# Two-pass adjacency propagation with layer norm and a guarded second stage

A Trainium2 kernel in raw Bass, and a series of changes to it. Each change is traced through the code, then its result is given.

The kernel streams the adjacency matrix in units of two row tiles by 512 columns through 23 SBUF slots, with the sync queue reloading a slot once its unit has been used, scanned and turned. For each of 10 column blocks the tensor engine sums `rows_in` against 20 units into `block_bank[c % 2]`; the vector engine turns those sums into `col_half`, `spread_block` spreads them over all partitions, and the scalar engine copies them into `col_sum`. `multiply_round` then multiplies `col_sum` with the turned adjacency blocks in three rounds per block, and the vector engine adds the rounds into `h_sum`. Layer norm and output follow from `h_sum`, while a runtime `flag` made from the units' square sums decides whether the message-passing branch runs. Counting semaphores between the engines order the hand-overs of slots, banks and buffers.

## The inputs

The reference program's inputs, by name, type and shape:

~~~text
x: float32 [5120, 64]
adj: float32 [5120, 5120]
L0_gnn_W_u: float32 [64, 64]
L0_gnn_diag_u: float32 [2048]
L0_gnn_par_u: float32 [2]
L0_gnn_W_i: float32 [64, 64]
L0_gnn_diag_i: float32 [3072]
L0_gnn_par_i: float32 [2]
L0_gnn_ln_gamma: float32 [64]
L0_gnn_ln_beta: float32 [64]
L1_gnn_W: float32 [64, 64]
L1_gnn_Theta: float32 [64, 64]
L1_gnn_Wq: float32 [64, 64]
L1_gnn_bq: float32 [64]
L1_gnn_Wv: float32 [64, 64]
L1_gnn_bv: float32 [64]
~~~

## The kernel

This version passes the check below. Parts that the changes do not touch are left out, as marked.

~~~python
import math
from contextlib import ExitStack
import concourse.bass as bass
from concourse import mybir
def adjacency_layers_kernel(nc, x, adj, w_ui, diag, par, gamma, beta,
                            w_qv, w_q, theta, b_q, b_v, out):
    f32 = mybir.dt.float32
    bf16 = mybir.dt.bfloat16
    i32 = mybir.dt.int32
    ALU = mybir.AluOpType
    ACT = mybir.ActivationFunctionType
    X = mybir.AxisListType.X
    P = 128
    N, D = x.shape
    T = N // P
    USER_TILES = 2048 // P
    CH = 512
    LN_EPS = 1e-5
    DEG_EPS = 1e-6
    SCALE = float(D) ** -0.5
    ROUNDS = 2
    THETA = [0.000244 + (1.0 - math.exp(-0.1 * it)) * (0.0003 - 0.000244) for it in range(ROUNDS)]
    CB = 512
    NB = N // CB
    KB = CB // 32
    UT = 2
    UPB = T // UT
    UNITS = NB * UPB
    SLOTS = 23
    SLOT = UT * CB
    ROUND_TILES = (16, 16, 8)
    ROUND_FIRST = (0, 16, 32)
    RPB = len(ROUND_TILES)
    NR = NB * RPB
    TURNED = KB * 16 * 32
    GT = 8
    LGROUPS = T // GT
    BOUND = 0.2
    assert math.exp(BOUND + 0.01) < THETA[0] * (N - math.sqrt(N * NB) * BOUND) and THETA[0] <= min(THETA)
    LIMIT = BOUND * BOUND
    BANKS = N // (2 * CH)
    HALF = N // 2
    RING = 4
    QUADS = 4
    QCOLS = N // QUADS
    BLOCKS = QCOLS // 32
    CUTS = 4
    BPT = BLOCKS // CUTS
    GROUP = 512
    GROUPS = N // GROUP
    TPG = GROUP // P
    RSUB = GROUP // 32
    pruned = nc.dram_tensor("pruned_adjacency", [N, N], f32, kind="Internal").ap()
    ctx = ExitStack()
    with ctx:
        def sb(name, shape, dt=f32):
            return ctx.enter_context(nc.sbuf_tensor(name, shape, dt))
        def sem(name):
            return ctx.enter_context(nc.semaphore(name))
        POOLED = SLOTS * SLOT + 2 * TURNED + N
# ... lines 61 to 67 left out
        X_SLOT, LN_SLOT = 16, 0
        x_all = pooled[:, SLOT * X_SLOT:SLOT * X_SLOT + T * D].rearrange("p (t d) -> p t d", d=D)
        def ln_buffer(i):
            a = SLOT * LN_SLOT + GT * D * i
            return pooled[:, a:a + GT * D].rearrange("p (t d) -> p t d", d=D)
# ... lines 73 to 122 left out
        def carve(width, parts=P):
            carved[0] += width
            return carved_from[0:parts, carved[0] - width:carved[0]]
# ... lines 126 to 150 left out
        pair = [ctx.enter_context(nc.psum_tensor(f"pair{b}", [P, 2 * CH], f32)) for b in range(4)]
# ... lines 152 to 246 left out
        block = ctx.enter_context(nc.Block())
        def half(h):
            return slice(D * h, D * h + D)
        def quadrant(a):
            return slice(32 * a, 32 * a + 32)
        def tiles_of_unit(v):
            first = UT * (v % UPB)
            return slice(first, first + UT)
        def round_of_tile(t):
            return 0 if t < 16 else 1 if t < 32 else 2
        def units_through(g):
            return (g // RPB) * UPB + (ROUND_FIRST[g % RPB] + ROUND_TILES[g % RPB]) // UT
        def turned_of(g):
            nt = ROUND_TILES[g % RPB]
            return turned_flat[g % 2][:, 0:KB * nt * 32].rearrange("p (b t r) -> p b t r", b=KB, t=nt)
        def h_of(j):
            at, nt = ROUND_FIRST[j] * P, ROUND_TILES[j]
            return h_sum[:, at:at + nt * P].rearrange("p (t a r) -> p a t r", a=QUADS, t=nt)
        def pair_bank(k):
            return bank[k % 2]
        def xw_bank(k, odd):
            to = (bank[2:4] if k % 2 == 0 else bank[6:8])[odd]
            return to[:, 0:GT // 2 * D].rearrange("p (t d) -> p t d", d=D)
        def group_tiles(k):
            return slice(GT * k, GT * k + GT)
        def over_row(ap):
            return ap.unsqueeze(2).to_broadcast([P, GT, D])
        def edges_may_survive(eng):
            eng.wait_ge(flag_made, 1)
            return eng.value_load(flag[0:1, 0:1], min_val=0, max_val=1)
        def turned_block(t, b):
            return turned[t][:, CH * b:CH * b + CH]
        def load_rows(sp, src, call, it):
            for s in range(RING):
                n = it * RING + s
                sp.wait_ge(rows_used, n + (call * T + 1))
                sp.dma_start(ring[s][:, :], src[bass.ds(n * P, P), :]).then_inc(rows_loaded[s], 16)
        def stage_rows(act, call, it):
            for s in range(RING):
                n = it * RING + s
                act.wait_ge(rows_used, n + (call * T + 1))
                act.copy(staged[s][:, :], rows_in[:, bass.ds(n, 1), :]).then_inc(tile_staged, 1)
        def multiply_rows(pe, call, it):
            for s in range(RING):
                n = it * RING + s
                pe.wait_ge(rows_loaded[s], (call * (T // RING) + it + 1) * 16)
                pe.wait_ge(tile_staged, n + (call * T + 1))
                for b in range(BANKS):
                    for h in range(2):
                        mm = pe.matmul(bank[b][half(h), :], staged[s][:, :],
                                       ring[s][:, HALF * h + CH * b:HALF * h + CH * b + CH],
                                       start=False, stop=False, skip_group_check=True)
                mm.then_inc(rows_used, 1)
        def clear_sums(pe):
            for b in range(BANKS):
                for h in range(2):
                    mm = pe.matmul(bank[b][half(h), :], zeros[:, 0:D], zeros[:, :],
                                   start=True, stop=False, skip_group_check=True)
        def copy_cols(act, h):
            to = cols_t.rearrange("p (b a c) -> p a b c", a=QUADS, b=BLOCKS)
            for b in range(BANKS):
                first, last = (HALF * h + b * CH) // 32, (HALF * h + (b + 1) * CH) // 32
                for a in range(2 * h, 2 * h + 2):
                    lo, hi = max(first, a * BLOCKS), min(last, (a + 1) * BLOCKS)
                    if lo < hi:
                        at = bank[b][half(h), 32 * (lo - first):32 * (hi - first)]
                        copied = act.copy(to[:, a, lo - a * BLOCKS:hi - a * BLOCKS, :],
                                          at.rearrange("p (b c) -> p b c", c=32))
            copied.then_inc(cols_copied, 1)
        def turn_cols(pe, b, to):
            for j in range(8):
                c0 = P * (8 * b + j)
                mm = pe.transpose(to[:, D * j:D * j + D], cols_t[:, c0:c0 + P], ident[half(0), half(0)])
            mm.then_inc(cols_turned, 1)
        def load_tile(sp, src, slot, g, q, signal):
            dst = ring[slot][:, :].rearrange("p (R k) -> p R k", R=RSUB)
            width = BPT * 32
            for a in range(QUADS):
                c0 = QCOLS * a + q * width
                piece_of = src[bass.ds(g * GROUP, GROUP), c0:c0 + width]
                sp.dma_start(dst[quadrant(a), :, :],
                             piece_of.rearrange("(R r) k -> r R k", r=32)).then_inc(signal, 16)
        def load_tiles(sp, src, l, it, units):
            for u in units:
                sp.wait_ge(halves_turned, (it * (2 * CUTS) + (l * GROUPS * CUTS + (u + 1))) * 2)
                load_tile(sp, src, u % RING, it * 2 + u // CUTS, u % CUTS, tiles_loaded[u % RING])
        def turn_tile(slot, to):
            tile = ring[slot][:, :].rearrange("p (R b c) -> p R b c", R=RSUB, b=BPT)
            flat = to[:, :].rearrange("p (b R r) -> p R b r", b=BPT, R=RSUB)
            for lo in (0, BPT // 2):
                nc.vector.transpose(flat[:, :, lo:lo + BPT // 2, :],
                                    tile[:, :, lo:lo + BPT // 2, :]).then_inc(halves_turned, 1)
        def turn_tiles(dve, l, it, units):
            for u in units:
                dve.wait_ge(tiles_loaded[u % RING], (it * 2 + (l * GROUPS + (u // RING + 1))) * 64)
                dve.wait_ge(tiles_used, it * (2 * CUTS) + (l * GROUPS * CUTS + (u + 1)))
                turn_tile(u % RING, turned[u % 2])
        def multiply_tile(pe, n, k, q):
            for j in range(BPT):
                if j % (BPT // 2) == 0:
                    pe.wait_ge(halves_turned, (n + RING) * 2 + (1 if j == 0 else 2))
                mm = pe.matmul(sum_bank[k][half(j % 2), :], cols[:, q * BPT + j, :],
                               turned_block(q % 2, j), start=(q == 0 and j < 2),
                               stop=(q == CUTS - 1 and j >= BPT - 2))
            mm.then_inc(tiles_used, 1)
        def close_group(pe, count, k, nat, closing):
            pe.wait_ge(sums_copied, count + 1)
            pe.wait_ge(nat_read, count + 1)
            for t in range(TPG):
                mm = pe.matmul(nat_bank[nat][:, D * t:D * t + D], sums[k][:, P * t:P * t + P],
                               closing, start=True, stop=True)
            mm.then_inc(nat_ready, 1)
        def multiply_tiles(pe, l, it, closing, units=range(2 * CUTS)):
            for u in units:
                k, q = u // CUTS, u % CUTS
                multiply_tile(pe, it * (2 * CUTS) + (l * GROUPS * CUTS + u), k, q)
                if q == CUTS - 1:
                    close_group(pe, it * 2 + (l * GROUPS + k), k, k, closing)
        def copy_sums(copy, k):
            copy(sums[k][:, :], sum_bank[k][:, :]).then_inc(sums_copied, 1)
        LN_STEPS = 6
        def sum_squares(act):
            for t in range(TPG):
                last = nc.scalar.activation(ln_y[:, t, :], ln_c[:, t, :], ACT.Square,
                                            accum_out=ln_sum[:, t:t + 1])
            last.then_inc(ln_sums, 1)
        def store_group(eng, g, src, signal):
            eng.dma_start(out.rearrange("(g t p) d -> g p t d", p=P, t=TPG)[bass.ds(g, 1)].squeeze(0),
                          src[:, :, :]).then_inc(signal, 16)
        def spread(ap):
            return ap.unsqueeze(2).to_broadcast([P, TPG, D])
        SUMS1, STEPS1 = 2, LN_STEPS
        class Steps:
            def __init__(self, pool, base):
                self.pool, self.base, self.done = pool, base, 0
            def wait(self):
                self.done += 1
                self.pool.wait_ge(ln_steps, self.base + self.done)
            def __call__(self, to, a, b, op):
                nc.gpsimd.tensor_tensor(to, a, b, op).then_inc(ln_steps, 1)
                self.wait()
        def layer_norm(pool, step, src, sums_base, dst, stored):
# ... lines 389 to 398 left out
        STAGES = 9
        PROJECT, EDGES, ATTEND, COMPRESS, TURN_XN, PRUNE, NODES, GATHER, SCATTER = range(STAGES)
        SHARERS = 4
        CHUNKS = N // CH
        def meet(eng, l, stage):
            eng.drain().then_inc(gate, 1)
            eng.wait_ge(gate, (l * STAGES + (stage + 1)) * SHARERS)
            eng.sem_inc(passed, 1)
        def sp_score_rows(sp, l, k):
            with sp.Fori(0, T) as i:
                n = (l * 2 + k) * T + i
                sp.dma_start(h_rows[:, :], adj[bass.ds(i * P, P), :]).then_inc(h_loaded, 16)
                if k == 1:
                    sp.wait_ge(pruned_made, l * T + i + 1)
                    sp.dma_start(pruned[bass.ds(i * P, P), :], logits[:, :]).then_inc(pruned_stored, 16)
                sp.wait_ge(row_folded, n + 1)
                sp.sem_inc(passed, 1)
# ... lines 416 to 442 left out
        def pe_score_rows(pe, l, k):
            moving = edge_t if k == 0 else xt_all
            with pe.Fori(0, T) as i:
                n = (l * 2 + k) * T + i
                pe.wait_ge(row_staged, n + 1)
                for c in range(CHUNKS):
                    if c >= 4:
                        pe.wait_ge(chunk_masked, n * CHUNKS + (c - 3))
                    pe.matmul(bank[c % 4][:, :], xt_tile[:, :], moving[:, CH * c:CH * c + CH],
                              start=True, stop=True).then_inc(chunk_scored, 1)
                if k == 0:
                    pe.wait_ge(recip_ready, n + 1)
# ... lines 455 to 457 left out
                else:
                    pe.wait_ge(pruned_made, l * T + i + 1)
                    for b in range(BLOCKS):
                        for a in range(QUADS):
                            c0 = QCOLS * a + 32 * b
                            mm = pe.matmul(bank[4][32 * a:32 * a + 32, b:b + 1], logits[:, c0:c0 + 32],
                                           ones[:, 0:1], start=True, stop=True)
                mm.then_inc(row_folded, 1)
        def act_score_rows(act, l, k):
            with act.Fori(0, T) as i:
                n = (l * 2 + k) * T + i
                act.wait_ge(max_ready, n + 1)
                nc.scalar.activation(logits[:, :], logits[:, :], ACT.Exp, bias=neg_max[:, :],
                                     accum_out=part_sum[:, :]).then_inc(exp_ready, 1)
        def dve_score_rows(dve, l, k):
            with dve.Fori(0, T) as i:
# ... lines 474 to 481 left out
                dve.wait_ge(chunk_masked, (n + 1) * CHUNKS)
                nc.vector.tensor_reduce(neg_max[:, :], logits[:, :], X, ALU.max, negate=True).then_inc(max_ready, 1)
                dve.wait_ge(exp_ready, n + 1)
                nc.vector.reciprocal(recip[:, :], part_sum[:, :]).then_inc(recip_ready, 1)
# ... lines 486 to 505 left out
        def node_chain(engine, l, stage):
            count, before = [0], 0 if stage == COMPRESS else COMPRESS_STEPS
            def step(who, make):
                if who is engine:
                    if count[0]:
                        engine.wait_ge(node_steps, l * (COMPRESS_STEPS + NODES_STEPS) + (before + count[0]))
                    make().then_inc(node_steps, 1)
                count[0] += 1
            v, a, p = nc.vector, nc.scalar, nc.tensor
            def tiles_of(ap):
                return ap.unsqueeze(2).to_broadcast([P, T, D])
            def sum_squares_of(src, dst):
                step(v, lambda: v.tensor_tensor(tmp, src, src, ALU.mult))
                step(v, lambda: v.tensor_reduce(dst, tmp, X, ALU.add))
                step(v, lambda: v.tensor_scalar(dst, dst, 1e-16, None, ALU.max))
            def softmax_mask(z, e, mask):
                step(v, lambda: v.tensor_reduce(part[:, :], z, X, ALU.max))
                step(v, lambda: v.tensor_scalar(diagonal[:, :], ident[:, :], part[:, :], None, ALU.mult))
                step(p, lambda: p.matmul(bank[0][:, 0:P], ones[:, :], diagonal[:, :], start=True, stop=True))
                step(v, lambda: v.tensor_reduce(neg_max[:, :], bank[0][:, 0:P], X, ALU.max, negate=True))
                step(a, lambda: a.activation(e, z, ACT.Exp, bias=neg_max[:, :], accum_out=part_sum[:, :]))
                step(p, lambda: p.matmul(bank[1][:, 0:1], ones[:, :], part_sum[:, :], start=True, stop=True))
                step(v, lambda: v.reciprocal(recip[:, :], bank[1][:, 0:1]))
                step(v, lambda: v.tensor_scalar(mask, e, recip[:, :], threshold[:, :], ALU.mult, ALU.is_ge))
            if stage == COMPRESS:
# ... lines 531 to 538 left out
                step(a, lambda: a.activation(feat_mag[:, :], node_a[:, :], ACT.Sqrt))
                step(v, lambda: v.tensor_scalar(node_a[:, :], feat_mag[:, :], 1e-8, None, ALU.max))
                step(v, lambda: v.reciprocal(node_b[:, :], node_a[:, :]))
                step(v, lambda: v.tensor_tensor(rows_in[:, :, :], x_cur[:, :, :], tiles_of(node_b[:, :]), ALU.mult))
            else:
                step(v, lambda: v.tensor_tensor(node_a[:, :], conn[:, :], feat_mag[:, :], ALU.mult))
                softmax_mask(node_a[:, :], node_b[:, :], node_c[:, :])
                step(v, lambda: v.tensor_scalar(node_a[:, :], conn[:, :], 0.0, None, ALU.is_gt))
                step(v, lambda: v.tensor_tensor(node_c[:, :], node_c[:, :], node_a[:, :], ALU.mult))
                step(v, lambda: v.tensor_tensor(node_c[:, :], node_c[:, :], comp_mask[:, :], ALU.mult))
                step(v, lambda: v.tensor_scalar(node_a[:, :], conn[:, :], DEG_EPS, None, ALU.max))
                step(a, lambda: a.activation(node_b[:, :], node_a[:, :], ACT.Sqrt))
                step(v, lambda: v.reciprocal(dv[:, :], node_b[:, :]))
                step(v, lambda: v.tensor_tensor(node_c[:, :], node_c[:, :], dv[:, :], ALU.mult))
                step(v, lambda: v.tensor_tensor(rows_in[:, :, :], xw_all[:, :, :], tiles_of(node_c[:, :]), ALU.mult))
                step(v, lambda: v.tensor_scalar(edge_deg[:, :], edge_deg[:, :], DEG_EPS, None, ALU.max))
                step(v, lambda: v.reciprocal(node_a[:, :], edge_deg[:, :]))
            assert count[0] == (COMPRESS_STEPS if stage == COMPRESS else NODES_STEPS)
        COMPRESS_STEPS, NODES_STEPS = 22, 19
        def pe_turn_x(pe, l, k):
            with pe.Fori(0, T) as i:
                n = (l * 2 + k) * T + i
                pe.wait_ge(x_staged, n + 1)
                pe.transpose(bank[0][:, 0:P], x_pad[:, :], ident[:, :]).then_inc(x_turned, 1)
                if k == 0:
                    pe.wait_ge(xt_ready, n + 1)
                    pe.matmul(bank[1][:, 0:2 * D], xt_tile[:, :], w_qv_sb[:, :], start=True, stop=True)
                    pe.matmul(bank[2][0:D, 0:P], w_q_sb[:, :], xt_tile[:, :],
                              start=True, stop=True).then_inc(projected, 1)
        def message_pe(pe):
            pe.sem_inc(rows_used, RING)
# ... lines 570 to 600 left out
        def act_turn_x(act, l, k):
            with act.Fori(0, T) as i:
                n = (l * 2 + k) * T + i
                act.wait_ge(x_turned, n + 1)
                if k == 0:
                    act.copy(xt_tile[:, :], bank[0][0:D, 0:P]).then_inc(xt_ready, 1)
                    act.wait_ge(projected, l * T + i + 1)
                    nc.scalar.activation(xt_all[:, bass.ds(i * P, P)], bank[2][0:D, 0:P], ACT.Identity,
                                         bias=b_q_sb[:, :]).then_inc(q_kept, 1)
                else:
                    act.copy(xt_all[:, bass.ds(i * P, P)], bank[0][0:D, 0:P]).then_inc(xt_ready, 1)
        def message_act(act):
            with act.Fori(0, ROUNDS) as l:
# ... lines 614 to 619 left out
                for b in range(BANKS):
                    for h in range(2):
                        c0 = HALF * h + CH * b
                        act.copy(edge_t[:, c0:c0 + CH], bank[b][half(h), :])
                meet(act, l, ATTEND)
                act_score_rows(act, l, 0)
# ... lines 626 to 640 left out
                with act.Fori(0, GROUPS // 2) as it:
                    for k in range(2):
                        act.wait_ge(tiles_used, (it * 2 + (l * GROUPS + (k + 1))) * CUTS + 2)
                        copy_sums(act.copy, k)
            meet(act, ROUNDS, PROJECT)
            act.wait_ge(msg_added, 1)
# ... lines 647 to 657 left out
        def dve_turn_x(dve, l, k):
            src = x_cur if k == 0 else rows_in
            with dve.Fori(0, T) as i:
                n = (l * 2 + k) * T + i
                nc.vector.tensor_copy(x_pad[:, 0:D], src[:, bass.ds(i, 1), :].squeeze(1)).then_inc(x_staged, 1)
                if k == 0:
                    m = l * T + i + 1
                    dve.wait_ge(projected, m)
                    nc.vector.tensor_copy(xw_all[:, bass.ds(i, 1), :].squeeze(1), bank[1][:, 0:D])
                    nc.vector.tensor_tensor(rows_in[:, bass.ds(i, 1), :].squeeze(1), bank[1][:, D:2 * D],
                                            b_v_sb[:, :], ALU.add).then_inc(row_kept, 1)
                    dve.wait_ge(q_kept, m)
                    dve.wait_ge(row_kept, m)
                else:
                    dve.wait_ge(xt_ready, n + 1)
        def message_dve(dve):
# ... lines 674 to 685 left out
            with dve.Fori(0, ROUNDS) as l:
# ... lines 687 to 711 left out
                with dve.Fori(0, GROUPS // 2) as it:
                    for k in range(2):
# ... lines 714 to 720 left out
                        nc.vector.tensor_scalar(x_cur[:, bass.ds(g * TPG, TPG), :], ln_c[:, :, :], 0.0, None,
                                                ALU.max).then_inc(msg_kept, 1)
                        dve.wait_ge(msg_kept, g + (l * GROUPS + 1))
            meet(dve, ROUNDS, PROJECT)
            nc.vector.tensor_tensor(x_cur[:, :, :], x_cur[:, :, :], x_all[:, :, :], ALU.add).then_inc(msg_added, 1)
        def message_pool(pool):
            pool.sem_inc(ln_stored, 16)
            pool.wait_ge(gate, (ROUNDS * STAGES + 1) * SHARERS)
            with pool.Fori(0, GROUPS) as g:
                step = Steps(pool, g * STEPS1)
                layer_norm(pool, step, ln_h, g * SUMS1, ln_out, (g + 1) * 16)
        @block.sync
        def _(sp):
# ... lines 734 to 737 left out
            for v in range(UNITS):
                s, t0, c0 = v % SLOTS, tiles_of_unit(v).start, CB * (v // UPB)
                if v >= SLOTS:
                    sp.wait_ge(unit_used, v - SLOTS + 1)
                    sp.wait_ge(unit_scanned, v - SLOTS + 1)
                    sp.wait_ge(unit_turned, v - SLOTS + 1)
                piece_of = adj[P * t0:P * (t0 + UT), c0:c0 + CB]
                sp.dma_start(slots[s].rearrange("p (t k) -> p t k", t=UT),
                             piece_of.rearrange("(t p) k -> p t k", p=P)).then_inc(unit_loaded[s], 16)
            before_last = (NB - 1) * UPB
            assert all(v < before_last for v in range(UNITS - SLOTS, UNITS) if X_SLOT <= v % SLOTS < X_SLOT + 3)
            sp.wait_ge(unit_used, before_last)
# ... lines 750 to 761 left out
        def _(pool):
            for tile, value in ((ident, 0.0), (mod32, 0.0), (center, 0.0), (spread_cols[0], 0.0), (spread_cols[1], 0.0),
                                (minus_half, -0.5), (inv_d, 1.0 / D), (neg_inv_d, -1.0 / D), (eps_tile, LN_EPS)):
                nc.gpsimd.memset(tile[:, :], value).then_inc(cleared, 1)
            pool.wait_ge(cleared, 9)
            nc.gpsimd.affine_select(out=ident[:, :], in_=ident[:, :], compare_op=ALU.not_equal, fill=1.0,
                                    base=0, pattern=[[-1, P]], channel_multiplier=1).then_inc(ident_made, 1)
            for i, k in enumerate(range(-3, 4)):
# ... lines 770 to 774 left out
            for q in range(QUADS):
                if q:
                    pool.wait_ge(spread_made, q)
                nc.gpsimd.tensor_copy(spread_cols[q % 2][quadrant(q), :],
                                      mod32[quadrant(q), :]).then_inc(spread_made, 1)
            pool.wait_ge(spread_made, QUADS)
# ... lines 781 to 789 left out
            for h in range(2):
                nc.gpsimd.tensor_scalar(center_t[:, half(h)], ident[half(0), half(0)], -1.0 / D, None,
                                        ALU.add).then_inc(center_made, 1)
            pool.wait_ge(x_summed, 1)
# ... lines 794 to 804 left out
            def root_c(k):
                pool.wait_ge(var_made, k + 1)
                nc.gpsimd.tensor_tensor(rstd[:, group_tiles(k)], var[:, group_tiles(k)], minus_half[:, :],
                                        ALU.pow).then_inc(rstd_made, 1)
            def root_y(k):
                pool.wait_ge(y_var_made, k + 1)
                nc.gpsimd.tensor_tensor(scale[:, group_tiles(k)], y_var[:, group_tiles(k)], minus_half[:, :],
                                        ALU.pow).then_inc(scale_made, 1)
            def root_x1(k):
                pool.wait_ge(y_summed, k + 1)
                nc.gpsimd.tensor_scalar(y_eps[:, group_tiles(k)], y_sum[:, group_tiles(k)], 1.0 / D, LN_EPS,
                                        ALU.mult, ALU.add).then_inc(x1_steps, 1)
                pool.wait_ge(x1_steps, 2 * k + 1)
                nc.gpsimd.tensor_tensor(x1_rstd[:, group_tiles(k)], y_eps[:, group_tiles(k)], minus_half[:, :],
                                        ALU.pow).then_inc(x1_steps, 1)
# ... lines 820 to 831 left out
                root_x1(k)
            with pool.If(edges_may_survive(pool) > 0):
                message_pool(pool)
        @block.scalar
        def _(act):
            act.dma_start(par_sb[:, :], par.partition_broadcast(P)).then_inc(scales_in, 16)
            act.dma_start(diag_sb[:, :], diag).then_inc(scales_in, 16)
            for h in range(2):
                act.dma_start(w_ui_sb[half(h), :], w_ui).then_inc(weights_in, 16)
            act.dma_start(gamma_sb[:, :], gamma).then_inc(norm_in, 16)
            act.dma_start(beta_sb[:, :], beta.partition_broadcast(P)).then_inc(norm_in, 16)
            for k in range(LGROUPS):
                act.wait_ge(pairs_turned, k + 1)
                act.copy(xt_pairs[:, CH * k:CH * k + CH], pair_bank(k)).then_inc(pairs_copied, 1)
            def scan(v):
                act.wait_ge(unit_loaded[v % SLOTS], 16 * (v // SLOTS + 1))
                if v >= 2:
                    act.wait_ge(unit_scanned, v - 1)
                nc.scalar.activation(scratch[v % 2][:, :], slots[v % SLOTS], ACT.Square,
                                     accum_out=square_sum[:, v:v + 1]).then_inc(unit_scanned, 1)
            def keep_cols(c):
                act.wait_ge(cols_spread, c + 1)
                if c >= 2:
                    act.wait_ge(round_done, RPB * (c - 1))
                for k in range(2):
                    kept = act.copy(col_sum[c % 2][:, :, 32 * k:32 * k + 32],
                                    spread_bank[k].rearrange("p (b i) -> p b i", b=KB))
                kept.then_inc(cols_kept, 1)
            for c in range(NB):
                for i in range(UPB):
                    scan(c * UPB + i)
                    if c == 0 and i == 15:
                        act.wait_ge(gamma_turned, 1)
                        act.copy(center[:, D:2 * D], bank[6][:, 0:D]).then_inc(center_kept, 1)
                    if c >= 1 and i == 1:
                        keep_cols(c - 1)
            keep_cols(NB - 1)
            def square_c(k):
                act.wait_ge(nat_made, k + 1)
                nc.scalar.activation(c_sq[k % 2][:, :, :], nat_pair[k % 2][:, :, 0:D],
                                     ACT.Square).then_inc(c_squared, 1)
            def square_y(k):
                act.wait_ge(y_made, k + 1)
                nc.scalar.activation(y_sq[k % 2][:, :, :], x_all[:, group_tiles(k), :],
                                     ACT.Square).then_inc(y_squared, 1)
            square_c(0)
            square_c(1)
            square_y(0)
            square_y(1)
            act.wait_ge(c_summed, 2)
            square_c(2)
# ... lines 883 to 893 left out
        def _(dve):
# ... lines 895 to 901 left out
            for k in range(LGROUPS):
                dve.wait_ge(x_loaded[k], 16)
                dve.wait_ge(xw_done, k + 1)
                for odd in range(2):
                    tiles = slice(GT * k + odd, GT * k + GT, 2)
                    scaled = nc.vector.tensor_tensor(rows_in[:, tiles, :], xw_bank(k, odd),
                                                     diag_sb[:, tiles].unsqueeze(2).to_broadcast([P, GT // 2, D]),
                                                     ALU.mult)
                scaled.then_inc(e_scaled, 1)
                dve.wait_ge(e_scaled, k + 1)
                nc.vector.tensor_tensor(rows_in[:, group_tiles(k), :], rows_in[:, group_tiles(k), :],
                                        x_first[:, group_tiles(k), :], ALU.add).then_inc(e_made, 1)
            dve.wait_ge(norm_in, 16 * 2)
            dve.wait_ge(center_made, 5)
            nc.vector.tensor_scalar(center_g, center_t[:, 0:D], gamma_sb[:, :], None, ALU.mult).then_inc(gamma_made, 1)
            nc.vector.tensor_reduce(beta_sum[:, :], beta_sb[:, :], X, ALU.add).then_inc(beta_steps, 1)
            dve.wait_ge(beta_steps, 1)
            nc.vector.tensor_scalar(beta_sum[:, :], beta_sum[:, :], 1.0 / D, None, ALU.mult).then_inc(beta_steps, 1)
            dve.wait_ge(beta_steps, 2)
            nc.vector.tensor_scalar(beta_sb[:, :], beta_sb[:, :], beta_sum[:, :], None,
                                    ALU.subtract).then_inc(beta_steps, 1)
            def turn_unit(g, i):
                v = units_through(g) - ROUND_TILES[g % RPB] // UT + i
                dve.wait_ge(unit_loaded[v % SLOTS], 16 * (v // SLOTS + 1))
                if g >= 2 and i == 0:
                    dve.wait_ge(round_done, g - 1)
                to = turned_of(g)[:, :, UT * i:UT * i + UT, :].rearrange("p b t r -> p t b r")
                nc.vector.transpose(to, slots[v % SLOTS].rearrange("p (t b r) -> p t b r", t=UT, b=KB)
                                    ).then_inc(unit_turned, 1)
            def turn_half(c):
                dve.wait_ge(unit_used, UPB * (c + 1))
                if c == 0:
                    dve.wait_ge(spread_made, QUADS)
                    dve.wait_ge(gamma_turned, 1)
                else:
                    dve.wait_ge(cols_spread, c)
                nc.vector.transpose(col_half[:, :], block_bank[c % 2]).then_inc(halves_turned_b, 1)
            def add_round(g):
                j, w = g % RPB, 32 * ROUND_TILES[g % RPB]
                dve.wait_ge(round_done, g + 1)
                if g >= RPB:
                    dve.wait_ge(round_added, g - RPB + 1)
                for a in range(QUADS):
                    to = h_of(j)[:, a, :, :]
                    share = round_bank[a][:, 0:w].rearrange("p (t r) -> p t r", r=32)
                    if g < RPB:
                        added = nc.vector.tensor_copy(to, share)
                    else:
                        added = nc.vector.tensor_tensor(to, to, share, ALU.add)
                added.then_inc(round_added, 1)
            dve.wait_ge(e_made, LGROUPS)
            for g in range(2):
                for i in range(ROUND_TILES[g] // UT):
                    turn_unit(g, i)
            turn_half(0)
            for g in range(NR - 2):
                if g == NR - 3:
                    dve.wait_ge(x_again, 16)
                    nc.vector.tensor_reduce(x_sum[:, :], x_all[:, :, :], X, ALU.add).then_inc(x_summed, 1)
                add_round(g)
                for i in range(ROUND_TILES[(g + 2) % RPB] // UT):
                    if (g + 2) % RPB == 0 and i == 2:
                        turn_half((g + 2) // RPB)
                    turn_unit(g + 2, i)
            dve.wait_ge(unit_scanned, UNITS)
            nc.vector.tensor_reduce(part_max[:, :], square_sum[:, :], X, ALU.max).then_inc(max_found, 1)
            dve.wait_ge(max_found, 2)
            nc.vector.tensor_reduce(all_max[0:1, :], block_bank[0][0:1, 0:P], X, ALU.max).then_inc(max_found, 1)
            dve.wait_ge(max_found, 3)
            nc.vector.tensor_scalar(flag[0:1, :], all_max[0:1, :], LIMIT, None, ALU.is_ge).then_inc(flag_made, 1)
            add_round(NR - 2)
            def sum_c(k):
                dve.wait_ge(c_squared, k + 1)
                tiles = group_tiles(k)
                nc.vector.tensor_reduce(c_sum[:, tiles], c_sq[k % 2][:, :, :], X, ALU.add).then_inc(c_summed, 1)
                dve.wait_ge(c_summed, k + 1)
                nc.vector.tensor_scalar(var[:, tiles], c_sum[:, tiles], 1.0 / D, LN_EPS,
                                        ALU.mult, ALU.add).then_inc(var_made, 1)
            def make_y(k):
                tiles = group_tiles(k)
                dve.wait_ge(rstd_made, k + 1)
                nc.vector.tensor_tensor(ln_t[k % 2][:, :, :], nat_pair[k % 2][:, :, D:2 * D],
                                        over_row(rstd[:, tiles]), ALU.mult).then_inc(t_made, 1)
                dve.wait_ge(t_made, k + 1)
                dve.wait_ge(x_steps, 1 + 3 * (k + 1))
                nc.vector.tensor_tensor(x_all[:, tiles, :], x_all[:, tiles, :], ln_t[k % 2][:, :, :],
                                        ALU.add).then_inc(y_made, 1)
            def sum_y(k):
                tiles = group_tiles(k)
                dve.wait_ge(y_squared, k + 1)
                nc.vector.tensor_reduce(y_sum[:, tiles], y_sq[k % 2][:, :, :], X, ALU.add).then_inc(y_summed, 1)
                dve.wait_ge(y_summed, k + 1)
                nc.vector.tensor_scalar(y_var[:, tiles], y_sum[:, tiles], (1.0 + LN_EPS) / D, LN_EPS * LN_EPS,
                                        ALU.mult, ALU.add).then_inc(y_var_made, 1)
            def make_out(k):
                tiles = group_tiles(k)
                dve.wait_ge(scale_made, k + 1)
                if k >= 2:
                    dve.wait_ge(out_stored[k % 2], 16 * (k // 2))
                nc.vector.tensor_tensor(ln_o[k % 2][:, :, :], x_all[:, tiles, :], over_row(scale[:, tiles]),
                                        ALU.mult).then_inc(out_made, 1)
# ... lines 1003 to 1026 left out
        def _(pe):
            def turn_pairs(k):
                pe.wait_ge(x_loaded[k], 16)
                if k >= 2:
                    pe.wait_ge(pairs_copied, k - 1)
                for j in range(GT // 2):
                    t = GT * k + 2 * j
                    mm = pe.transpose(pair_bank(k)[:, P * j:P * j + P],
                                      x_first[:, t:t + 2, :].rearrange("p t d -> p (t d)"), ident[:, :])
                mm.then_inc(pairs_turned, 1)
            def multiply_x(k):
                pe.wait_ge(pairs_copied, k + 1)
                if k >= 2:
                    pe.wait_ge(e_scaled, k - 1)
                for t in range(GT * k, GT * k + GT):
                    odd, w = t % 2, 0 if t < USER_TILES else 1
                    mm = pe.matmul(xw_bank(k, odd)[:, t % GT // 2, :], xt_pairs[half(odd), P * (t // 2):P * (t // 2) + P],
                                   w_ui_sb[half(odd), D * w:D * w + D], start=True, stop=True)
                mm.then_inc(xw_done, 1)
            def multiply_unit(v):
                c, i, s = v // UPB, v % UPB, v % SLOTS
                pe.wait_ge(unit_loaded[s], 16 * (v // SLOTS + 1))
                if i == 0 and c >= 2:
                    pe.wait_ge(halves_turned_b, c - 1)
                for k in range(UT):
                    mm = pe.matmul(block_bank[c % 2][half(k), :], rows_in[:, UT * i + k, :],
                                   slots[s][:, CB * k:CB * k + CB], start=(i == 0), stop=(i == UPB - 1))
                mm.then_inc(unit_used, 1)
            def spread_block(c):
                pe.wait_ge(halves_turned_b, c + 1)
                if c == 0:
                    pe.wait_ge(center_kept, 1)
                else:
                    pe.wait_ge(cols_kept, c)
                for k in range(2):
                    mm = pe.matmul(spread_bank[k], spread_cols[k][:, :], col_half[:, :], start=True, stop=True)
                mm.then_inc(cols_spread, 1)
            def multiply_round(g):
                w, to = 32 * ROUND_TILES[g % RPB], turned_of(g)
                pe.wait_ge(unit_turned, units_through(g))
                if g % RPB == 0:
                    pe.wait_ge(cols_kept, g // RPB + 1)
                if g:
                    pe.wait_ge(round_added, g)
                for b in range(KB):
                    for a in range(QUADS):
                        mm = pe.matmul(round_bank[a][half(b % 2), 0:w],
                                       col_sum[g // RPB % 2][quadrant(a), b, :],
                                       to[quadrant(a), b, :, :].rearrange("p t r -> p (t r)"),
                                       start=(b < 2), stop=(b >= KB - 2))
                mm.then_inc(round_done, 1)
            def close_tiles(k):
                pe.wait_ge(round_added, NR - RPB + round_of_tile(GT * k) + 1)
                if k >= 2:
                    pe.wait_ge(t_made, k - 1)
                for i in range(GT):
                    t = GT * k + i
                    mm = pe.matmul(nat_pair[k % 2][:, i, :], h_sum[:, P * t:P * t + P], center[:, :],
                                   start=True, stop=True)
                mm.then_inc(nat_made, 1)
            pe.wait_ge(ident_made, 1)
            turn_pairs(0)
            turn_pairs(1)
            pe.wait_ge(weights_in, 16 * 2)
            multiply_x(0)
            for k in range(LGROUPS):
                if k + 2 < LGROUPS:
                    turn_pairs(k + 2)
                if k + 1 < LGROUPS:
                    multiply_x(k + 1)
                pe.wait_ge(e_made, k + 1)
                for v in range(GT // UT * k, GT // UT * (k + 1)):
                    multiply_unit(v)
                if k == LGROUPS - 2:
                    pe.wait_ge(gamma_made, 1)
                    pe.matmul(bank[6][:, 0:D], center_t, center_g, start=True, stop=True).then_inc(gamma_turned, 1)
            for g in range(NR):
                c, j = g // RPB, g % RPB
                ahead = [(c + 1) * UPB + t // UT for t in range(ROUND_FIRST[j], ROUND_FIRST[j] + ROUND_TILES[j], UT)
                         if c + 1 < NB]
                first = 2 if c == 0 else 0
                if j == 0:
                    for v in ahead[:first]:
                        multiply_unit(v)
                    spread_block(c)
                for v in ahead[first if j == 0 else 0:]:
                    multiply_unit(v)
                multiply_round(g)
                if g == NR - 3:
                    pe.wait_ge(max_found, 1)
                    pe.matmul(block_bank[0][0:1, 0:P], part_max[:, :], ident[:, :],
                              start=True, stop=True).then_inc(max_found, 1)
                if g == NR - 2:
                    pe.wait_ge(flag_made, 1)
                    close_tiles(0)
                    close_tiles(1)
            for k in range(2, LGROUPS):
                close_tiles(k)
            with pe.If(edges_may_survive(pe) > 0):
                message_pe(pe)
_INS = ("x", "adj", "w_ui", "diag", "par", "gamma", "beta", "w_qv", "w_q", "theta", "b_q", "b_v")
def kernel(**inputs):
    import numpy as np
    import concourse.bacc as bacc
    from concourse.bass_utils import run_bass_kernel_spmd as run
    a = {k: np.asarray(v) for k, v in inputs.items()}
    laid = {
        "x": a["x"],
        "adj": a["adj"],
        "w_ui": np.concatenate([a["L0_gnn_W_u"], a["L0_gnn_W_i"]], axis=1),
        "diag": np.ascontiguousarray(np.concatenate([a["L0_gnn_diag_u"], a["L0_gnn_diag_i"]]).reshape(-1, 128).T),
        "par": np.concatenate([a["L0_gnn_par_u"], a["L0_gnn_par_i"]]),
        "gamma": a["L0_gnn_ln_gamma"].reshape(-1, 1),
        "beta": a["L0_gnn_ln_beta"],
        "w_qv": np.concatenate([a["L1_gnn_W"], a["L1_gnn_Wv"]], axis=1),
# ... lines 1142 to 1148 left out
    for name in _INS:
        v = np.ascontiguousarray(laid[name])
        arrays[f"in_{name}"] = v
        args.append(nc.dram_tensor(f"in_{name}", v.shape, mybir.dt.from_np(v.dtype), kind="ExternalInput").ap())
    shape = a["x"].shape
    args.append(nc.dram_tensor("out_0", shape, mybir.dt.from_np(a["x"].dtype), kind="ExternalOutput").ap())
# ... lines 1155 to 1158 left out
~~~

## The check

Each version is built for the chip and then run in the instruction-level simulator with its race detector on. The run must end, and the outputs must be finite and agree with the reference within bounds. A version can fail by a data race (a PSUM bank conflict among them), a semaphore race, a deadlock, NaN or inf, wrong values, a read of memory that it has not written, or a refusal by the build. The simulator fills memory that was never written with NaN and refuses most reads of bytes that still belong to an earlier tile.

## Change 1, to the kernel above

~~~diff
--- before.py
+++ after.py
@@ -1058,8 +1058,10 @@
                     pe.wait_ge(center_kept, 1)
                 else:
                     pe.wait_ge(cols_kept, c)
-                for k in range(2):
-                    mm = pe.matmul(spread_bank[k], spread_cols[k][:, :], col_half[:, :], start=True, stop=True)
+                for f in range(2):
+                    for h in range(2):
+                        mm = pe.matmul(spread_bank[h][:, CB // 2 * f:CB // 2 * (f + 1)], spread_cols[f][half(h), :],
+                                       col_half[half(h), 0:CB // 2], start=True, stop=True)
                 mm.then_inc(cols_spread, 1)
             def multiply_round(g):
                 w, to = 32 * ROUND_TILES[g % RPB], turned_of(g)
~~~

The change makes `spread_block` issue four matmuls, each contracting one half of the partitions over the first `CB // 2` columns of `col_half` and writing half the columns of `spread_bank[h]`. Two things are to be checked: whether `col_half[half(h), 0:CB // 2]` holds complete column sums as `multiply_unit` and `turn_half` leave them, and whether `keep_cols` reads `spread_bank` in the order in which `spread_block` writes it.

`multiply_unit` writes `block_bank[c % 2][half(k), :]`, so partitions 0 to 63 hold 64 features summed over the even tiles and partitions 64 to 127 the same features over the odd tiles, each for all 512 columns. `turn_half` transposes 32 by 32 blocks independently, so each result stays on its partition half and in its column block. `col_half[half(h), 0:CB // 2]` therefore holds only one tile parity, and only blocks 0 to 7 of 16. Columns 256 to 511 enter no matmul.

`spread_bank[h]` takes `spread_cols[0]` results in columns 0 to 255 and `spread_cols[1]` results in columns 256 to 511. `keep_cols` still reads `spread_bank[k].rearrange("p (b i) -> p b i", b=KB)` as 16 blocks of features 32k to 32k + 31. For `k` = 0, blocks 0 to 7 receive even-tile sums alone, and blocks 8 to 15 receive features 32 to 63 of blocks 0 to 7.

Every wait and increment keeps its count, so the run ends, but `multiply_round` multiplies wrong column sums and `add_round` puts the results into `h_sum`.

Verdict: it gives wrong values.

Result: the version gave wrong values.

~~~text
output 0 (5120, 64): relative error 5.062e-01 (under 2e-2 is asked for); farthest at (1724, 61): -1.9155380725860596 for 1.3807185888290405
~~~

## Change 2, to the kernel above

~~~diff
--- before.py
+++ after.py
@@ -853,9 +853,10 @@
                 act.wait_ge(cols_spread, c + 1)
                 if c >= 2:
                     act.wait_ge(round_done, RPB * (c - 1))
-                for k in range(2):
-                    kept = act.copy(col_sum[c % 2][:, :, 32 * k:32 * k + 32],
-                                    spread_bank[k].rearrange("p (b i) -> p b i", b=KB))
+                for h in range(2):
+                    to = col_sum[c % 2][:, KB // 2 * h:KB // 2 * (h + 1), :]
+                    kept = act.copy(to.rearrange("p b (f i) -> p f b i", f=2),
+                                    spread_bank[h].rearrange("p (f b i) -> p f b i", f=2, i=32))
                 kept.then_inc(cols_kept, 1)
             for c in range(NB):
                 for i in range(UPB):
@@ -1049,8 +1050,11 @@
                 if i == 0 and c >= 2:
                     pe.wait_ge(halves_turned_b, c - 1)
                 for k in range(UT):
-                    mm = pe.matmul(block_bank[c % 2][half(k), :], rows_in[:, UT * i + k, :],
-                                   slots[s][:, CB * k:CB * k + CB], start=(i == 0), stop=(i == UPB - 1))
+                    t = UT * i + k
+                    for h in range(2):
+                        at = CB * k + CB // 2 * h
+                        mm = pe.matmul(block_bank[c % 2][half(h), 0:CB // 2], rows_in[:, t, :],
+                                       slots[s][:, at:at + CB // 2], start=(t == 0), stop=(t == T - 1))
                 mm.then_inc(unit_used, 1)
             def spread_block(c):
                 pe.wait_ge(halves_turned_b, c + 1)
@@ -1058,8 +1062,10 @@
                     pe.wait_ge(center_kept, 1)
                 else:
                     pe.wait_ge(cols_kept, c)
-                for k in range(2):
-                    mm = pe.matmul(spread_bank[k], spread_cols[k][:, :], col_half[:, :], start=True, stop=True)
+                for f in range(2):
+                    for h in range(2):
+                        mm = pe.matmul(spread_bank[h][:, CB // 2 * f:CB // 2 * (f + 1)], spread_cols[f][half(h), :],
+                                       col_half[half(h), 0:CB // 2], start=True, stop=True)
                 mm.then_inc(cols_spread, 1)
             def multiply_round(g):
                 w, to = 32 * ROUND_TILES[g % RPB], turned_of(g)
~~~

The change has `multiply_unit` put each column half of a block on its own partition half of `block_bank`, and adapts `spread_block` and `keep_cols` to that layout. Two things are to be checked: whether `start=(t == 0)` opens one sum over all `T` tiles on each partition half, and whether every column of `block_bank[c % 2]` that `turn_half` reads has been written and is free of other accesses.

Within a block `t = UT * i + k` runs from 0 to 39, and `start` is set at `t` = 0 alone. The two matmuls of that tile write partitions 0 to 63 and 64 to 127. The Trainium skill's page "PSUM — Partial Sum Buffer" limits what a start clears to the quadrants its matmul writes, so neither clears the other's sum. Each half gathers all 40 tiles.

Both matmuls name `0:CB // 2`, columns 0 to 255. `turn_half(0)` waits for `unit_used` at 20, which the last unit of block 0 signals; units of block 1 go to `block_bank[1]`, so no matmul writes the bank being read. The transpose, however, still takes the whole of `block_bank[c % 2]`, 512 columns. `multiply_unit`, whose signal it waits on, leaves columns 256 to 511 of `block_bank[0]` unwritten, and the vector engine reads them. `turn_pairs` and `multiply_x` have not filled them: in the passing kernel they run between the units of block 0 and would overwrite its sums if they shared its bank.

On a chip the leftovers would land in columns 256 to 511 of `col_half`, which the new `spread_block` never reads; only the simulator's rule on unwritten memory is broken.

Verdict: it reads memory that it has not written, or goes out of bounds.

Result: the version read memory that it had not written, or went out of bounds.

~~~text
RuntimeError: Attempt to read data for psum tensor pair2 (id: 3) accessed memory that's partially uninitialized
~~~

## Change 3, to the kernel above

~~~diff
--- before.py
+++ after.py
@@ -853,9 +853,10 @@
                 act.wait_ge(cols_spread, c + 1)
                 if c >= 2:
                     act.wait_ge(round_done, RPB * (c - 1))
-                for k in range(2):
-                    kept = act.copy(col_sum[c % 2][:, :, 32 * k:32 * k + 32],
-                                    spread_bank[k].rearrange("p (b i) -> p b i", b=KB))
+                for h in range(2):
+                    to = col_sum[c % 2][:, KB // 2 * h:KB // 2 * (h + 1), :]
+                    kept = act.copy(to.rearrange("p b (f i) -> p f b i", f=2),
+                                    spread_bank[h].rearrange("p (f b i) -> p f b i", f=2, i=32))
                 kept.then_inc(cols_kept, 1)
             for c in range(NB):
                 for i in range(UPB):
@@ -935,7 +936,7 @@
                     dve.wait_ge(gamma_turned, 1)
                 else:
                     dve.wait_ge(cols_spread, c)
-                nc.vector.transpose(col_half[:, :], block_bank[c % 2]).then_inc(halves_turned_b, 1)
+                nc.vector.transpose(col_half[:, 0:CB // 2], block_bank[c % 2][:, 0:CB // 2]).then_inc(halves_turned_b, 1)
             def add_round(g):
                 j, w = g % RPB, 32 * ROUND_TILES[g % RPB]
                 dve.wait_ge(round_done, g + 1)
@@ -1049,8 +1050,11 @@
                 if i == 0 and c >= 2:
                     pe.wait_ge(halves_turned_b, c - 1)
                 for k in range(UT):
-                    mm = pe.matmul(block_bank[c % 2][half(k), :], rows_in[:, UT * i + k, :],
-                                   slots[s][:, CB * k:CB * k + CB], start=(i == 0), stop=(i == UPB - 1))
+                    t = UT * i + k
+                    for h in range(2):
+                        at = CB * k + CB // 2 * h
+                        mm = pe.matmul(block_bank[c % 2][half(h), 0:CB // 2], rows_in[:, t, :],
+                                       slots[s][:, at:at + CB // 2], start=(t == 0), stop=(t == T - 1))
                 mm.then_inc(unit_used, 1)
             def spread_block(c):
                 pe.wait_ge(halves_turned_b, c + 1)
@@ -1058,8 +1062,10 @@
                     pe.wait_ge(center_kept, 1)
                 else:
                     pe.wait_ge(cols_kept, c)
-                for k in range(2):
-                    mm = pe.matmul(spread_bank[k], spread_cols[k][:, :], col_half[:, :], start=True, stop=True)
+                for f in range(2):
+                    for h in range(2):
+                        mm = pe.matmul(spread_bank[h][:, CB // 2 * f:CB // 2 * (f + 1)], spread_cols[f][half(h), :],
+                                       col_half[half(h), 0:CB // 2], start=True, stop=True)
                 mm.then_inc(cols_spread, 1)
             def multiply_round(g):
                 w, to = 32 * ROUND_TILES[g % RPB], turned_of(g)
~~~

The change puts the two column halves of a block on the two partition halves of `block_bank`, and adapts `turn_half`, `spread_block` and `keep_cols` to that layout. Two things are to be checked: whether each partition half of `spread_cols[f]` alone spreads the features that `spread_block` needs, and whether `keep_cols` leaves `col_sum` in the block and feature order that `multiply_round` reads.

`multiply_unit` now leaves columns 256h to 256h + 255 of a block on partitions 64h to 64h + 63, summed over all 40 tiles, in bank columns 0 to 255. `turn_half` transposes exactly these, so quadrant 2h + f of `col_half` holds features 32f to 32f + 31 of blocks 8h to 8h + 7. The pool engine zeroes both `spread_cols` and copies `mod32[quadrant(q), :]` into `spread_cols[q % 2]`, so inside `half(h)` only quadrant 2h + f of `spread_cols[f]` is filled. One partition half thus picks the 32 wanted features, and each sum is already complete.

`spread_bank[h]` receives f = 0 in columns 0 to 255 and f = 1 in 256 to 511. The second `start=True` clears written-bits of the bank, not data, so the first half stays. `keep_cols` waits for `cols_spread`, set by the last of the four matmuls, reads `(f b i)` with 2, 8 and 32, and writes block 8h + b, feature 32f + i. All 16 blocks and 64 features land where `col_sum[g // RPB % 2][quadrant(a), b, :]` expects them.

Verdict: it passes the check.

Result: the version passed the check.
